# A change to a kernel

A Trainium2 kernel in raw Bass. Each change is traced through the code before it is run; then its result is given, and at the end why.

## The inputs

The reference program's inputs, by name, type and shape:

~~~text
x: float32 [16, 256, 256]
ctx_1024: float32 [16, 77, 256]
g_xattn: float32 [2]
g_ffn: float32 [2]
L0_xattn_Wq: float32 [256, 256]
L0_xattn_bq: float32 [256]
L0_xattn_Wk: float32 [256, 256]
L0_xattn_bk: float32 [256]
L0_xattn_Wv: float32 [256, 256]
L0_xattn_bv: float32 [256]
L0_xattn_Wo: float32 [256, 256]
L0_xattn_bo: float32 [256]
L0_ffn_w_gate: float32 [768, 256]
L0_ffn_w_up: float32 [768, 256]
L0_ffn_w_down: float32 [256, 768]
L1_xattn_Wq: float32 [256, 512]
L1_xattn_Wk: float32 [256, 512]
L1_xattn_Wv: float32 [256, 512]
L1_xattn_Wo: float32 [512, 256]
L1_xattn_bo: float32 [256]
L1_ffn_W_exp: float32 [256, 1024]
L1_ffn_b_exp: float32 [1024]
L1_ffn_up_weights: float32 [10, 512, 2, 2]
L1_ffn_up_bias: float32 [1024]
L1_ffn_down_weights: float32 [10, 512, 2, 2]
L1_ffn_W_con: float32 [1024, 256]
L1_ffn_b_con: float32 [256]
L1_ffn_down_bias: float32 [256]
~~~

## The kernel

This version passes the check below. Parts that the changes do not touch are left out, as marked.

~~~python
import math
from contextlib import ExitStack
import concourse.bass as bass
from concourse import mybir
F32 = mybir.dt.float32
F32R = mybir.dt.float32r
I16 = mybir.dt.int16
U16 = mybir.dt.uint16
ALU = mybir.AluOpType
ACT = mybir.ActivationFunctionType
AX = mybir.AxisListType
P = 128
D = 256
# ... lines 14 to 17 left out
S = 77
NT = B * TT
# ... lines 20 to 26 left out
HID1 = 1024
# ... lines 28 to 34 left out
def quantise_weights(dve, w, code, scale, i, k, step, done):
# ... lines 36 to 42 left out
    if k == 0:
        dve.tensor_reduce(scale[:, 0, :], flat, AX.X, ALU.max, apply_absolute_value=True).then_inc(step, 1)
    elif k == 1:
        dve.tensor_scalar(scale[:, 1, :], scale[:, 0, :], 1.0 / 7.0, TINY, ALU.mult, ALU.max).then_inc(step, 1)
    elif k == 2:
        dve.reciprocal(scale[:, 2, :], scale[:, 1, :]).then_inc(step, 1)
# ... lines 49 to 54 left out
def stacked_attention(nc, env, wqkv, wo, bq, bk, bv, gbias, gate, picks, ctx_t, x_in):
# ... lines 56 to 64 left out
    NG = TT * HEADS // 4
# ... lines 66 to 77 left out
    with ctx:
        def sb(name, shape, dt=F32):
            return ctx.enter_context(nc.sbuf_tensor(f"a0_{name}", shape, dt))
        def sem(name):
            sems.append(nc.alloc_semaphore(f"a0_{name}"))
            return sems[-1]
# ... lines 84 to 99 left out
        tg = sb("tg", [P, 1])
# ... lines 101 to 147 left out
        def ln_normalise(act, b):
            act.wait_ge(ln_nmr, b + 1)
            for t in range(TT):
                last = act.activation(xn[:, t, :], xtile(b, t), ACT.Identity, bias=nmr[:, t:t + 1],
                                      scale=rstd[:, t:t + 1])
# ... lines 153 to 159 left out
        with setup:
            def tmp(name, shape, dt=F32):
                return setup.enter_context(nc.sbuf_tensor(f"a0_{name}", shape, dt))
# ... lines 163 to 189 left out
            def _(sp):
# ... lines 191 to 200 left out
                sp.dma_start(gate_raw[:], gate).then_inc(small_in, 16)
# ... lines 202 to 227 left out
            def _(act):
                for n, cols in enumerate(W_PARTS):
                    act.wait_ge(w_in[n], 16)
                    act.activation(w_of["hi"][n], w_raw[:, :, cols], ACT.Copy).then_inc(w_rounded, 1)
                    if n == 0:
                        for i, (n0, nn) in enumerate(KN):
                            act.wait_ge(c_in[i], 16)
                            act.activation(c_hi[:, :, n0:n0 + nn], c_raw[:, :, n0:n0 + nn],
                                           ACT.Copy).then_inc(c_rounded, 1)
                act.wait_ge(o_in, 16)
                act.activation(wo_hi[:], wo_raw[:], ACT.Copy).then_inc(o_rounded, 1)
                act.wait_ge(small_in, 16 * N_SMALL)
                act.activation(tg[:], gate_raw[:], ACT.Tanh).then_inc(g_done, 1)
                act.wait_ge(cleared, 1)
                act.activation(pick[0:HEADS, :, :], pick_raw[:], ACT.Copy).then_inc(picked, 1)
# ... lines 243 to 330 left out
        FT = HID0 // P
# ... lines 332 to 498 left out
        def _(act):
            def step(what, b, par):
                if what == "xt":
                    act.wait_ge(xt_ready, b + 1)
                    act.activation(xt_hi[:].rearrange("p a b -> p (a b)"), T0[:, :], ACT.Copy).then_inc(xt_rounded, 1)
# ... lines 504 to 511 left out
                elif what == "mt":
                    act.wait_ge(mt_ready, b + 1)
                    act.activation(mt[0:HEADS, par, :], MX[0:HEADS, 0:T], ACT.Copy).then_inc(mt_copied, 1)
                elif what in ("s0", "s1", "s2", "s3", "s4", "s5", "s6", "s7"):
# ... lines 516 to 519 left out
                    act.activation(prob[0:S, n % 4, :, :].rearrange("p a b -> p (a b)"), (S0, S1)[n % 2][0:S, :],
                                   ACT.Exp, scale=SCALE).then_inc(probs, 1)
                elif what in ("p1", "p3", "p5", "p7"):
# ... lines 523 to 526 left out
                    act.activation(heads_out[:, quad % 2, :], PV[:, 0:T], ACT.Copy).then_inc(outs_copied, 1)
                elif what == "at0":
                    act.wait_ge(at_ready, b + 1)
                    act.activation(at_hi[:].rearrange("p a b -> p (a b)"), T1[:, :], ACT.Copy).then_inc(at_rounded, 1)
                elif what[:4] == "turn":
                    n = (b - FW_FROM) * 3 + int(what[4])
                    act.wait_ge(fw_turned, n + 1)
                    act.activation(FW_TURNS[n][1][0], T0[:, :], ACT.Copy).then_inc(fw_rounded, 1)
                elif what == "xn":
                    ln_normalise(act, b)
                elif what == "st2":
# ... lines 538 to 540 left out
                    for t in range(TT):
                        last = act.activation(xn2[:, t, :], xtile(b, t), ACT.Identity, bias=nmr2[:, t:t + 1],
                                              scale=rstd2[:, t:t + 1])
# ... lines 544 to 546 left out
        def _(dve):
            dve.sem_inc(x_updated, 1)
            def step(what, b, par):
# ... lines 550 to 583 left out
                elif what[:2] == "mx":
                    g = int(what[2])
                    t, k = g // (NG // TT), g % (NG // TT)
                    dve.wait_ge(mx_scores, b * NG + g + 1)
# ... lines 588 to 622 left out
        def _(pe):
            def step(what, b, par):
# ... lines 625 to 654 left out
                elif what[:2] == "mx":
# ... lines 656 to 662 left out
                    if not (isinstance(b, int) and b == 0 and g == 0):
                        pe.wait_ge(mx_taken, b * NG + g)
# ... lines 665 to 670 left out
                elif what == "mt":
                    pe.wait_ge(mx_taken, (b + 1) * NG)
# ... lines 673 to 744 left out
    for name, shape, _ in shapes:
# ... lines 746 to 748 left out
    for name, shape, dt in reversed(shapes):
# ... lines 750 to 759 left out
def late_attention(nc, env, gbias, gate):
# ... lines 761 to 766 left out
    NG = TT * HEADS // 4
# ... lines 768 to 782 left out
    with ctx:
        def sb(name, shape, dt=F32, side="left"):
            return ctx.enter_context(nc.sbuf_tensor(f"a1_{name}", shape, dt, side=side))
        def sem(name):
            sems.append(nc.alloc_semaphore(f"a1_{name}"))
            return sems[-1]
# ... lines 789 to 797 left out
        tg = sb("tg", [P, 1])
# ... lines 799 to 870 left out
        def _(sp):
# ... lines 872 to 906 left out
            sp.dma_start(nxt.v, nxt.w2_dram).then_inc(nxt.v_in, 16)
# ... lines 908 to 943 left out
        def _(act):
            def pick(n):
                act.activation(kb[:, n, :, 1, :, :], late["pick_raw"][:, :, :, 0:S], ACT.Copy).then_inc(picked, 1)
            def step(what, b, par):
                if what == "xn":
                    if isinstance(b, int) and b == 0:
                        act.dma_start(gate_raw[:], gate).then_inc(small_in, 16)
# ... lines 951 to 957 left out
                    for t in range(TT):
                        last = act.activation(xn[:, t, :], xtile(b, t), ACT.Identity, bias=nmr[:, t:t + 1],
                                              scale=rstd[:, t:t + 1])
# ... lines 961 to 963 left out
                elif what == "xt":
                    act.wait_ge(xt_ready, b + 1)
                    act.activation(xt_hi[:].rearrange("p a b -> p (a b)"), X0[:, :], ACT.Copy).then_inc(xt_rounded, 1)
                elif what in ("q0", "q1"):
# ... lines 968 to 978 left out
                    act.activation(q_hi[:, 2 * n:2 * n + 2, :].rearrange("p a b -> p (a b)"), (T0, X0)[n][:, :],
                                   ACT.Copy).then_inc(q_rounded, 1)
# ... lines 981 to 989 left out
                elif what == "mt":
                    if isinstance(b, int) and b == 0:
                        act.wait_ge(small_in, 32)
                        act.activation(tg[:], gate_raw[:], ACT.Tanh).then_inc(g_done, 1)
# ... lines 994 to 1002 left out
                elif what in ("s0", "s1", "s2", "s3"):
# ... lines 1004 to 1007 left out
                    act.activation(prob[0:S, n % 2, :, :].rearrange("p a b -> p (a b)"),
                                   (S0, S1)[n % 2][0:S, :], ACT.Exp, scale=SCALE).then_inc(probs, 1)
                elif what[:4] == "turn":
# ... lines 1011 to 1013 left out
                    act.activation(nxt.w1_hi[:, c, t0 * P:(t0 + 4) * P], turn_banks[n % 2][:, :],
                                   ACT.Copy).then_inc(nxt.w1_rounded, 1)
                elif what == "next_x":
# ... lines 1017 to 1019 left out
                    for c in range(DC):
                        act.wait_ge(nxt.xt_ready, c + 1)
                        act.activation(nxt.xt_hi[:, 0, c, :], turn_banks[c][:, :], ACT.Copy).then_inc(nxt.xt_rounded, 1)
                elif what == "next_w2":
                    act.wait_ge(nxt.small_in, 48)
                    act.activation(nxt.tg[:], nxt.tg[:], ACT.Tanh).then_inc(nxt.g_done, 1)
                    act.wait_ge(nxt.v_in, 16)
                    act.activation(nxt.w2_hi[:], nxt.v, ACT.Copy).then_inc(nxt.v_rounded, 1)
                    act.activation(warm[:], gate_raw[:], ACT.Gelu)
                elif what in ("at0", "at1"):
                    n = int(what[2])
                    act.wait_ge(at_ready, b * NP + n + 1)
                    act.activation(at_hi[:, 2 * n:2 * n + 2, :].rearrange("p a b -> p (a b)"), T1[:, :],
                                   ACT.Copy).then_inc(at_rounded, 1)
# ... lines 1034 to 1037 left out
        def _(dve):
            dve.sem_inc(x_updated, 1)
            def step(what, b, par):
# ... lines 1041 to 1058 left out
                elif what == "ln":
# ... lines 1060 to 1071 left out
                    if isinstance(b, int) and b == 2:
                        dve.wait_ge(g_done, 1)
                        dve.tensor_scalar(gb[:], bo_raw[:], tg[:, 0:1], None, ALU.mult).then_inc(gb_ready, 1)
# ... lines 1075 to 1128 left out
                elif what in ("mx0", "mx1", "mx2", "mx3"):
                    g = int(what[2])
                    t, h0 = g // (NG // TT), 4 * (g % (NG // TT))
                    dve.wait_ge(mx_scores, b * NG + g + 1)
# ... lines 1133 to 1154 left out
        def _(pe):
            def step(what, b, par):
# ... lines 1157 to 1167 left out
                elif what[:4] == "turn":
                    n = int(what[4])
                    c, t0 = nxt.TURNS[n]
                    if n == 0:
                        pe.wait_ge(nxt.u_in, 16)
                        pe.wait_ge(mx_taken, B * NG)
# ... lines 1174 to 1212 left out
                elif what in ("mx0", "mx1", "mx2", "mx3"):
# ... lines 1214 to 1223 left out
                    if not (isinstance(b, int) and b == 0 and g == 0):
                        pe.wait_ge(mx_taken, b * NG + g)
# ... lines 1226 to 1230 left out
                elif what == "mt":
                    pe.wait_ge(mx_taken, (b + 1) * NG)
# ... lines 1233 to 1297 left out
def quantised_ffn(nc, env, gate, butterfly):
    bf = butterfly
    xres, banks, ident = env["xres"], env["banks"], env["ident"]
    T0, T1, X0, X1, S0, S1, O0, O1 = banks
    FT = HID0 // P
# ... lines 1303 to 1305 left out
    with ctx:
        def sb(name, shape, dt=F32):
            return ctx.enter_context(nc.sbuf_tensor(f"f0_{name}", shape, dt))
        def sem(name):
            sems.append(nc.alloc_semaphore(f"f0_{name}"))
            return sems[-1]
        scales = sb("scales", [P, 5])
        codes = sb("codes", [P, 5])
        small = sb("small", [P, 6])
        unit = sb("unit", [P, 5])
        tg = sb("tg", [P, 1])
# ... lines 1317 to 1319 left out
        SX, SG, SU, S2, SO = range(5)
# ... lines 1321 to 1324 left out
        HT = HID1 // P
# ... lines 1326 to 1328 left out
        NG = 32
        GW = FT * NT * P // NG
        flat = hid[:].rearrange("p b f t -> p (b f t)")
        cmax = sb("cmax", [P, NG + 1 + FT * NT * P // 1024])
        x_dram = env["x_dram"]
        def gate_part(i):
            return flat[:, i * GW:(i + 1) * GW]
        w_all = env["first_ffn"].w_all
        w_hi, w_lo = w_all[:, :, 0, :, :], w_all[:, :, 1, :, :]
        spent = [w_all[:, net, :, :, :].rearrange("p a c n -> p (a c n)") for net in range(2)]
        NCH = 24
        CW = FT * NT * P // NCH
        NR = 3
# ... lines 1342 to 1352 left out
        def scale_steps(dve, k, n, done):
            ks = slice(k, k + n)
# ... lines 1355 to 1364 left out
            dve.tensor_tensor(codes[:, ks], small[:, 0:n], unit[:, ks], ALU.mult).then_inc(done, 1)
            dve.wait_ge(done, 5)
        def top_stage(pool, y, own, pair, net, i, multiplied, added, at):
            n = y.shape[2]
            r = 1 << i if net == 0 else HT >> (i + 1)
            pool.tensor_tensor(own, y, top_coef[:, net, i, 0, :].unsqueeze(2).to_broadcast([P, HT, n]), ALU.mult)
            yv, pv, cv = (x.rearrange("p (k two s) d -> p k two s d", two=2, s=r) for x in (
                y, pair, top_coef[:, net, i, 1, :].unsqueeze(2).to_broadcast([P, HT, n])))
            for half in range(2):
                if r == 1:
                    last = pool.tensor_tensor(pv[:, :, half, 0, :], yv[:, :, 1 - half, 0, :], cv[:, :, half, 0, :],
                                              ALU.mult)
                    continue
                for k in range(HT // (2 * r)):
                    last = pool.tensor_tensor(pv[:, k, half, :, :], yv[:, k, 1 - half, :, :], cv[:, k, half, :, :],
# ... lines 1380 to 1384 left out
        with ExitStack() as ph:
            def tmp(name, shape, dt=F32):
                return ph.enter_context(nc.sbuf_tensor(f"f0_{name}", shape, dt))
            sig = tmp("sig", [P, 2, GW])
            xn = sig[:].rearrange("p a n -> p (a n)")[:, 0:GTT * D].rearrange("p (t d) -> p t d", d=D)
            scode = tmp("scode", [P, 2, GW], U16)
            xcode = scode[:].rearrange("p a n -> p (a n)")[:, 0:GTT * D].bitcast(I16).rearrange("p (t d) -> p t d", d=D)
# ... lines 1392 to 1403 stand in the diff
            top_scode = tmp("top_scode", [P, 1], U16)
            x_scaled, x_coded, x_float, xt_ready, xt_rounded, xt_split = (sem(x) for x in (
                "x_scaled", "x_coded", "x_float", "xt_ready", "xt_rounded", "xt_split"))
            x_saved, x_back = ([sem(f"{x}{par}") for par in range(2)] for x in ("x_saved", "x_back"))
            prods, stored, g_maxed, u_maxed = (sem(x) for x in ("prods", "stored", "g_maxed", "u_maxed"))
            t_max, t_all, t_scale = sem("t_max"), sem("t_all"), sem("t_scale")
# ... lines 1410 to 1415 stand in the diff
            coef_in, z_in, z_mul, z_add, z_sent = (sem(x) for x in ("coef_in", "z_in", "z_mul", "z_add", "z_sent"))
            mm = [X0, X1, S0, S1, O0, O1]
            QW = D // 4
            z_top = ubuf[:].rearrange("p n t -> p (n t)").rearrange("p (t d) -> p t d", d=D)
            z_parts = gcode[:].rearrange("p n k -> p (n k)")[:, 0:4 * HT * QW].bitcast(F32).rearrange(
                "p (n t d) -> p n t d", n=2, d=QW)
            ORDER = [G - 2, G - 1] + list(range(G - 2))
# ... lines 1423 to 1427 left out
            def path(net, s):
                n = HT * (2 << s)
                at = 2 * LOWEST + net * n if s == LOW - 1 else net * LOWEST + n - 2 * HT
                return paths[:, at:at + n].rearrange("p (t m) -> p t m", t=HT)
            CHUNKS_AT = [FIRST_CHUNK + i * (GATES - FIRST_CHUNK) // NG for i in range(NG)]
            def chunks_after(u):
                return [i for i in range(NG) if CHUNKS_AT[i] == u]
            block = ph.enter_context(nc.Block())
            @block.vector
            def _(dve):
# ... lines 1438 to 1440 left out
                        dve.tensor_tensor(xt_lo[:, g % 2, c, :], (T0, T1)[c][:, :],
                                          xt_hi[:, g % 2, c, :].bitcast(F32), ALU.subtract).then_inc(xt_split, 1)
                def up_max(u):
                    dve.wait_ge(stored, GATES + u + 2)
# ... lines 1445 to 1455 stand in the diff
                dve.tensor_reduce(small[:, 4:5], env["amax_x"][:], AX.X, ALU.max).then_inc(x_max, 1)
                dve.wait_ge(x_all, 1)
                scale_steps(dve, SX, 1, x_scale)
                dve.tensor_scalar(x_step[:], env["rstd_all"][:], codes[:, SX:SX + 1], None, ALU.mult).then_inc(x_scaled, 1)
                dve.tensor_scalar(x_start[:], env["nmr_all"][:], codes[:, SX:SX + 1], None, ALU.mult).then_inc(x_scaled, 1)
# ... lines 1461 to 1478 left out
                dve.tensor_copy(unit[:, SG:SG + 1], scales[:, SX:SX + 1])
# ... lines 1480 to 1484 left out
                scale_steps(dve, SG, 1, t_scale)
                dve.tensor_scalar(unit[:, S2:S2 + 1], scales[:, SG:SG + 1], 1.0 / 65536, None, ALU.mult)
                dve.tensor_reduce(top[:], gmax[:, 0, :], AX.X, ALU.max).then_inc(topped, 1)
                dve.wait_ge(topped, 1)
                dve.tensor_scalar(top_code[:], top[:], codes[:, SG:SG + 1], None, ALU.mult).then_inc(top_coded, 1)
                for u in range(GATES):
                    if u % 2:
                        up_max(u - 1)
                    for i in chunks_after(u - 1):
                        gate(i)
                for i in chunks_after(GATES - 1):
                    gate(i)
# ... lines 1497 to 1499 left out
                dve.tensor_tensor(cmax[:, NG:NG + 1], top_code[:], top_scode[:], ALU.mult).then_inc(gated, 1)
            @block.tensor
            def _(pe):
# ... lines 1503 to 1513 left out
                def product(net, m, f, par):
                    if m >= 6:
                        pe.wait_ge(stored, m - 5)
                    for c in range(DC):
                        cols = slice(f * P, (f + 1) * P)
                        last = three_passes(nc, mm[m % 6][:, :], w_hi[:, net, c, cols], w_lo[:, net, c, cols],
# ... lines 1520 to 1539 left out
            def _(act):
                def encode(g, tiles=GTT):
                    if g > 0:
                        act.wait_ge(x_float, g)
                    for t in range(tiles):
                        n = g * GTT + t
                        last = act.activation(xcode[:, t, :], xres[:, n, :], ACT.Identity, bias=x_start[:, n:n + 1],
                                              scale=x_step[:, n:n + 1])
                    last.then_inc(x_coded, 1)
                def cast(g, tiles=GTT):
# ... lines 1550 to 1552 left out
                    act.activation(xn[:, 0:tiles, :], xcode[:, 0:tiles, :], ACT.Copy).then_inc(x_float, 1)
                def turned(g):
                    if g >= 2:
                        act.wait_ge(x_saved[g % 2], 32 * (g // 2))
                    for c in range(DC):
# ... lines 1558 to 1575 stand in the diff
                act.wait_ge(x_half, 2)
                encode(1)
                turned(0)
                cast(1)
                for g in range(G):
                    for f in range(FT):
# ... lines 1582 to 1584 left out
                            encode(g + 2)
                        if f == 4 and g + 2 < G:
                            cast(g + 2)
                        if g == PATH_GROUP and f == 0:
                            act.wait_ge(blocks_stored, 16)
# ... lines 1590 to 1595 stand in the diff
                    m = GATES + u
                    act.wait_ge(prods, m + 1)
                    if u >= NU:
                        act.wait_ge(u_sent[u % NU], 16 * (u // NU))
                        act.wait_ge(u_maxed, (u - NU) // 2 + 1)
                    act.activation(ubuf[:, u % NU, :], mm[m % 6][:, :], ACT.Copy).then_inc(stored, 1)
                    if u == FIRST_CHUNK - 1:
                        act.wait_ge(t_scale, 5)
                        gate_code(0)
                    if u == FIRST_CHUNK + 1:
                        act.wait_ge(top_coded, 1)
                        act.activation(top_sig[:], top_code[:], ACT.Sigmoid,
                                       scale=scales[:, SG:SG + 1]).then_inc(top_sigged, 1)
                    for i in chunks_after(u):
                        if i + 1 < NG:
# ... lines 1611 to 1613 left out
            def _(pool):
                pool.dma_start(top_coef[:], bf["top_coef"]).then_inc(coef_in, 16)
                pool.dma_start(z_top, bf["w_con"].rearrange("(t p) d -> p t d", p=P)).then_inc(z_in, 16)
                pool.wait_ge(paths_in, 16)
                for s in range(1, LOW):
                    for net in range(2):
                        if s > 1:
                            pool.wait_ge(composed[net], s - 1)
                        before = path(net, s - 1)
                        if net == 0:
                            now = path(net, s).rearrange("p t (b m) -> p t b m", b=2)
                            before = before.unsqueeze(2).to_broadcast([P, HT, 2, 1 << s])
                        else:
                            now = path(net, s).rearrange("p t (m b) -> p t m b", b=2)
                            before = before.unsqueeze(3).to_broadcast([P, HT, 1 << s, 2])
                        pool.tensor_tensor(now, before, now, ALU.mult).then_inc(composed[net], 1)
                stages = [(q, i) for q in range(4) for i in range(TOP)]
                pool.wait_ge(coef_in, 16)
                pool.wait_ge(z_in, 16)
# ... lines 1633 to 1642 stand in the diff
                            sp.wait_ge(composed[net], LOW - 1)
                        sp.dma_start(bf["blocks_dram"], paths[:, 2 * LOWEST:2 * LOWEST + 2 * HT * P]).then_inc(
                            blocks_stored, 16)
                    sp.wait_ge(xt_split, (g + 1) * DC)
                    for part, tile in enumerate((xt_hi, xt_lo)):
                        sp.dma_start(x_dram[g, part], tile[:, g % 2, :, :].bitcast(F32)).then_inc(x_saved[g % 2], 16)
                sp.wait_ge(z_add, 4 * TOP)
                sp.dma_start(bf["w2_dram"], z_top).then_inc(z_sent, 16)
# ... lines 1651 to 1664 left out
                for i in range(NR):
                    written = ORDER.index(i * CW // (2 * FT * T)) * FT + FT
# ... lines 1667 to 1673 left out
        blocks = sb("blocks", [P, 2, HT, P])
        blocks_in, y_in, z_in = sem("blocks_in"), sem("y_in"), sem("z_back")
        with ExitStack() as ph:
            def tmp(name, shape, dt=F32):
                return ph.enter_context(nc.sbuf_tensor(f"f0_{name}", shape, dt))
            ucode = tmp("ucode", [P, 2, CW], I16)
            gcode = tmp("g2code", [P, 2, CW], I16)
# ... lines 1681 to 1687 left out
            def act_codes(i):
                return i - sum(n < i for n in DVE_CODES)
            block = ph.enter_context(nc.Block())
            @block.sync
            def _(sp):
                def u_in(i):
                    before = i - NR
                    if before in DVE_CODES:
                        sp.wait_ge(u_coded, DVE_CODES.index(before) + 1)
                    else:
                        sp.wait_ge(ucoded, act_codes(before) + 1)
                    fetch_up(sp, i)
                for n in range(len(u_sent)):
# ... lines 1701 to 1718 stand in the diff
                        last = pe.matmul(unit_bank[n][:, (t - 2 * n) * D:(t - 2 * n + 1) * D], blocks[:, 0, t, :],
                                         y[:, t, 0:D], start=True, stop=True)
                    last.then_inc(unit_prod, 1)
                for t in range(HT):
                    last = pe.matmul(unit_bank[HT // 2][:, t:t + 1], blocks[:, 0, t, :], y[:, t, D:D + 1], start=True,
# ... lines 1724 to 1726 left out
            def _(act):
                def u_code(i):
                    act.wait_ge(u_back[i % NR], 16 * (i // NR + 1))
                    act.activation(ucode[:, i % 2, :], uback[i % NR], ACT.Identity,
                                   scale=codes[:, SU:SU + 1]).then_inc(ucoded, 1)
                def chunk(i):
# ... lines 1733 to 1736 left out
                    act.activation(gcode[:, i % 2, :], part(i), ACT.Identity, scale=minus[:, 0:1]).then_inc(g2coded, 1)
                def unit(n):
                    act.wait_ge(unit_prod, n + 1)
                    if n < HT // 2:
                        act.activation(y[:, 2 * n:2 * n + 2, 0:D],
                                       unit_bank[n][:, :].rearrange("p (t d) -> p t d", d=D), ACT.Copy)
                    else:
# ... lines 1744 to 1749 stand in the diff
                    if i >= UNITS_FROM:
                        unit(i - UNITS_FROM)
            @block.vector
            def _(dve):
                def o_max(i):
                    dve.wait_ge(multiplied, i + 1)
                    dve.tensor_reduce(cmax[:, NG + 1 + i:NG + 2 + i], part(i), AX.X, ALU.max,
                                      apply_absolute_value=True).then_inc(d_maxed, 1)
                dve.tensor_copy(unit[:, SU:SU + 1], scales[:, SX:SX + 1])
                dve.tensor_reduce(small[:, 5:6], cmax[:, 0:NG + 1], AX.X, ALU.max)
# ... lines 1760 to 1763 left out
                dve.tensor_scalar(minus[:], codes[:, S2:S2 + 1], -1.0, None, ALU.mult).then_inc(d_scale, 1)
                dve.tensor_tensor(unit[:, SO:SO + 1], scales[:, S2:S2 + 1], scales[:, SU:SU + 1], ALU.mult)
                for i in range(NCH):
                    if i in DVE_CODES:
                        dve.wait_ge(u_coded, DVE_CODES.index(i) + 1)
                    dve.wait_ge(g2coded, i + 1)
                    dve.tensor_tensor(part(i), gcode[:, i % 2, :], ucode[:, i % 2, :],
                                      ALU.mult).then_inc(multiplied, 1)
                    if i + 1 in DVE_CODES:
# ... lines 1773 to 1778 left out
                        dve.tensor_scalar(ucode[:, (i + 1) % 2, :], uback[(i + 1) % NR], codes[:, SU:SU + 1], None,
# ... lines 1780 to 1785 left out
        with ExitStack() as ph:
# ... lines 1787 to 1792 left out
            def v_rows(i):
                return slice(i * P, min((i + 1) * P, B * S))
# ... lines 1795 to 1803 left out
            ocode = ph.enter_context(nc.sbuf_tensor("f0_ocode", [P, 2, FT, T], I16))
# ... lines 1805 to 1813 left out
            v_stage = blocks[:].rearrange("p n t m -> p (n t m)")[:, 0:NSTAGE * HEADS * DV].rearrange(
# ... lines 1815 to 1831 left out
            def _(pool):
                pool.wait_ge(unit_out, HT // 2)
                pool.memset(v_stage[:, :, :, DV - 1:DV], 1.0).then_inc(v_ones, 1)
                for i in range(TOP):
                    pool.wait_ge(y_own, HT * (i + 1))
                    for k in range(2):
                        tiles = slice(k * HT // 2, (k + 1) * HT // 2)
# ... lines 1839 to 1856 left out
            def _(sp):
                cols = {"wq": slice(0, inner), "wk": slice(inner, 2 * inner), "wv": slice(2 * inner, 3 * inner)}
# ... lines 1859 to 1874 left out
                def fetch_values(half, stored):
# ... lines 1876 to 1879 left out
                    sp.dma_start(late["values"][0:S, bs, :, :].rearrange("p b h v -> p b (h v)"),
                                 late["v_dram"][bs.start * S:bs.stop * S, :].rearrange("(b s) n -> s b n", s=S),
                                 ).then_inc(late["values_in"][half], 16)
                sp.wait_ge(unit_out, HT // 2)
                sp.dma_start(bf["w2_dram"], z[:]).then_inc(z_stored, 16)
# ... lines 1885 to 1900 left out
                for i in range(NV):
                    save_values(i)
                    if i == 2:
# ... lines 1904 to 1906 left out
                        for a in range(2):
                            half = slice(a * P // 2, (a + 1) * P // 2)
                            sp.dma_start(late["kz0"][half, :, a, :].bitcast(F32),
                                         late["k_dram"][half, 0, :, 0:S]).then_inc(first.kz_in[0], 16)
                    if i == 3:
                        sp.wait_ge(y_add, 2 * TOP)
                        sp.dma_start(bf["w1_dram"], y[:]).then_inc(y_stored, 16)
# ... lines 1914 to 1920 left out
            def _(dve):
                dve.tensor_reduce(small[:, 4:5], cmax[:, NG + 1:NG + 1 + NCH], AX.X, ALU.max).then_inc(e_max, 1)
                dve.wait_ge(e_all, 1)
                scale_steps(dve, SO, 1, e_scale)
                dve.tensor_tensor(back[:], scales[:, SO:SO + 1], tg[:, 0:1], ALU.mult).then_inc(e_scale, 1)
# ... lines 1926 to 1998 left out
            def _(act):
                def hi(b):
# ... lines 2001 to 2003 left out
                    act.activation(o_hi[:, b % 2, :, :], ocode[:, b % 2, :, :], ACT.Copy).then_inc(o_rounded, 1)
                def round_context(n):
# ... lines 2006 to 2008 left out
                    act.activation(late["c_hi"][:, :, at], c_raw(n), ACT.Copy).then_inc(l_rounded["c"], 1)
                def round_late(name):
                    act.wait_ge(l_in[name], 16)
                    act.activation(late[f"{name}_hi"][:], raw_of(name), ACT.Copy).then_inc(l_rounded[name], 1)
                def round_key(n):
# ... lines 2014 to 2019 left out
                    act.activation(k_stage[:, n % 2, 0, 0:width], kv_banks[n % 4][:, 0:width],
                                   ACT.Copy).then_inc(k_rounded, 1)
                def move_values(i):
                    at = v_rows(i)
                    rows = slice(0, at.stop - at.start)
# ... lines 2025 to 2029 left out
                    act.activation(v_stage[rows, i % NSTAGE, :, 0:DV - 1],
                                   kv_banks[(NK + i) % 4][rows, :].rearrange("p (h v) -> p h v", h=HEADS),
                                   ACT.Copy).then_inc(v_done, 1)
                for n in range(HT // 2):
                    act.wait_ge(unit_prod, n + 1)
                    act.activation(z[:, 2 * n:2 * n + 2, :], kv_banks[n][:, :].rearrange("p (t d) -> p t d", d=D),
                                   ACT.Copy).then_inc(unit_out, 1)
# ... lines 2037 to 2040 left out
                def top(i, n):
                    t = n % HT
                    if n < HT:
                        if n == 0 and i > 0:
                            act.wait_ge(y_add, 2 * i)
                        act.activation(y_pair[:, t, :], y[:, t ^ (1 << i), :], ACT.Identity,
                                       scale=top_coef[:, 0, i, 1, t:t + 1]).then_inc(y_mul, 1)
                    else:
                        if n == HT:
                            act.wait_ge(y_mul, HT * (i + 1))
                        act.activation(y[:, t, :], y[:, t, :], ACT.Identity,
                                       scale=top_coef[:, 0, i, 0, t:t + 1]).then_inc(y_own, 1)
                for b in range(4, B + 2):
# ... lines 2054 to 2058 left out
                    if b == 16:
                        act.wait_ge(first.xt_ready, 1)
                        act.activation(xt_hi, T1[:, :].rearrange("p (c t) -> p c t", c=DC), ACT.Copy).then_inc(first.xt_rounded, 1)
# ... lines 2062 to 2076 left out
                    if b == 14:
                        act.wait_ge(first.ln_nmr, 1)
                        for t in range(TT):
                            last = act.activation(xn[:, t, :], xres[:, t, :], ACT.Identity,
                                                  bias=first.nmr[:, t:t + 1], scale=first.rstd[:, t:t + 1])
                        last.then_inc(first.ln_xn, 1)
                    i, half = (b - 4) // 3, (b - 4) % 3
                    if i < TOP and half < 2:
                        for n in range(half * HT, (half + 1) * HT):
                            top(i, n)
            @block.tensor
            def _(pe):
# ... lines 2089 to 2107 left out
                def key_product(n):
# ... lines 2109 to 2112 left out
                    for kc in range(DC):
                        at, cols = slice(b0 * S, (b0 + nb) * S), slice(c * P, (c + 1) * P)
# ... lines 2115 to 2118 left out
                def value_product(i):
                    at = v_rows(i)
                    pe.wait_ge(l_split["wv"], 1)
                    bank_free(NK + i)
                    for kc in range(DC):
                        last = three_passes(nc, kv_banks[(NK + i) % 4][0:at.stop - at.start, :], late["c_hi"][:, kc, at],
                                            late["c_lo"][:, kc, at], late["wv_hi"][:, kc, :], late["wv_lo"][:, kc, :],
                                            kc == 0, kc == DC - 1)
# ... lines 2127 to 2133 stand in the diff
                    for t in range(2 * n, 2 * n + 2):
                        last = pe.matmul(kv_banks[n][:, (t - 2 * n) * D:(t - 2 * n + 1) * D], blocks[:, 1, t, :],
                                         z[:, t, :], start=True, stop=True)
                    last.then_inc(unit_prod, 1)
                for b in range(B):
# ... lines 2139 to 2157 left out
                for n in range(2):
                    for c in range(2):
                        cols = slice((2 * n + c) * P, (2 * n + c + 1) * P)
# ... lines 2161 to 2166 left out
class FirstFfn:
    def __init__(self, nc, stack):
        FT = HID0 // P
# ... lines 2170 to 2175 left out
        def sb(name, shape, dt=F32):
            return stack.enter_context(nc.sbuf_tensor(f"a1_{name}", shape, dt))
        def sem(name):
            self.sems.append(nc.alloc_semaphore(f"a1_{name}"))
            return self.sems[-1]
# ... lines 2181 to 2189 left out
class NextFfn:
    def __init__(self, nc, stack, h_banks, w1_dram, w2_dram, up_bias, out_bias, gate):
        self.sems = []
        def sb(name, shape, dt=F32):
            return stack.enter_context(nc.sbuf_tensor(f"f1_{name}", shape, dt))
        def sem(name):
            self.sems.append(nc.alloc_semaphore(f"f1_{name}"))
            return self.sems[-1]
        HT = HID1 // P
        self.w1_dram, self.w2_dram, self.up_bias, self.out_bias, self.gate = w1_dram, w2_dram, up_bias, out_bias, gate
# ... lines 2200 to 2202 left out
        self.w1_hi, self.w1_lo = sb("w1_hi", [P, DC, HID1], F32R), sb("w1_lo", [P, DC, HID1], F32R)
# ... lines 2204 to 2209 left out
        self.b1, self.ub, self.ob, self.tg = sb("b1", [P, HT]), sb("ub", [P, HT]), sb("ob", [P, 2, D]), sb("tg", [P, 1])
# ... lines 2211 to 2221 left out
def butterfly_ffn(nc, env, out):
    xres, banks, ident = env["xres"], env["banks"], env["ident"]
    T0, T1, X0, X1, S0, S1, O0, O1 = banks
    HT = HID1 // P
# ... lines 2226 to 2228 left out
    with ctx:
        def sb(name, shape, dt=F32):
            return ctx.enter_context(nc.sbuf_tensor(f"f1_{name}", shape, dt))
        def sem(name):
            sems.append(nc.alloc_semaphore(f"f1_{name}"))
            return sems[-1]
        nxt = env["next"]
        w1_hi, w1_lo, w2_hi, w2_lo, b1, tg, ob = (nxt.w1_hi, nxt.w1_lo, nxt.w2_hi, nxt.w2_lo, nxt.b1, nxt.tg, nxt.ob)
# ... lines 2237 to 2275 left out
        def _(dve):
            def xtile(g, t):
                return xres[:, bass.ds(g * GTT + t, 1), :].rearrange("p o d -> p (o d)")
            def step(what, n, g, par):
                if what == "ln":
                    if isinstance(g, int) and g < 2:
                        if g == 0:
                            dve.tensor_scalar(gb[:], ob[:, 0, :], tg[:, 0:1], None, ALU.mult).then_inc(gb_ready, 1)
# ... lines 2284 to 2333 left out
        def _(act):
            def step(what, n, g, par):
                if what == "x":
                    for c in range(DC):
                        act.wait_ge(xt_ready, g * DC + c + 1)
                        act.activation(xt_hi[:, par, c, :], (T0, T1)[c][:, :], ACT.Copy).then_inc(xt_rounded, 1)
# ... lines 2340 to 2392 left out
def build(nc, a, out):
    with ExitStack() as ctx:
        env = {"banks": [ctx.enter_context(nc.psum_tensor(f"bank{n}", [P, 512], F32)) for n in range(8)],
               "x_dram": nc.dram_tensor("x_spill", (NT * P // GT - 2, 2, P, DC, GT), F32, kind="Internal").ap(),
               "u_dram": nc.dram_tensor("u_spill", (P, B, HID0 // P, T), F32, kind="Internal").ap()}
        env["ffn_weights"] = {name: a[name] for name in ("w_gate", "w_up", "w_down")}
        butterfly = {name: a[name] for name in ("top_coef", "low_paths", "w_con", "w_exp_t")}
        butterfly["blocks_dram"] = nc.dram_tensor("blocks_spill", (P, 2 * HID1), F32, kind="Internal").ap()
        butterfly["w1_dram"] = nc.dram_tensor("w1_spill", (P, HID1 // P, D + 1), F32, kind="Internal").ap()
        butterfly["w2_dram"] = nc.dram_tensor("w2_spill", (P, HID1 // P, D), F32, kind="Internal").ap()
        for name, shape in (("xres", [P, NT, D]), ("ident", [P, P]), ("nmr_all", [P, NT]),
                            ("rstd_all", [P, NT]), ("amax_x", [P, B])):
# ... lines 2405 to 2459 left out
        row = np.arange(P)[:, None]
# ... lines 2461 to 2479 left out
    chunk, beside, row, tile = np.ix_(range(2), range(2), range(16), range(4))
# ... lines 2481 to 2514 left out
~~~

## The check

Each version is built for the chip and then run in the instruction-level simulator with its race detector on. The run must end, and the outputs must be finite and agree with the reference within bounds. A version can fail by a data race, a semaphore race, a deadlock, NaN or inf, wrong values, a read of memory that it has not written, or a refusal by the build. The simulator fills memory that was never written with NaN and refuses most reads of bytes that still belong to an earlier tile.

## Change 1, to the kernel above

~~~diff
--- before.py
+++ after.py
@@ -1392,12 +1392,17 @@
             xt_hi = tmp("xt_hi", [P, 2, DC, GT], F32R)
             xt_lo = tmp("xt_lo", [P, 2, DC, GT], F32R)
             NU = 4
+            NC = 4
             GATES = G * FT
+            ACT_CODES = list(range(0, NG, 4))
+            ACT_SIGMA = list(range(2, NG, 4))
+            def before(those, i):
+                return sum(n < i for n in those)
             ubuf = tmp("ubuf", [P, NU, GT])
             gmax = tmp("gmax", [P, 2, GATES // 2])
             x_step = tmp("x_step", [P, NT])
             x_start = tmp("x_start", [P, NT])
-            gcode = tmp("gcode", [P, 3, GW], I16)
+            gcode = tmp("gcode", [P, NC, GW], I16)
             top = tmp("top", [P, 1])
             top_code = tmp("top_code", [P, 1], I16)
             top_sig = tmp("top_sig", [P, 1])
@@ -1410,6 +1415,7 @@
             gcoded, sig_ready, scoded, gated = (sem(x) for x in ("gcoded", "sig_ready", "scoded", "gated"))
             topped, top_coded, top_sigged, top_scoded = (sem(x) for x in ("topped", "top_coded", "top_sigged", "top_scoded"))
             x_half = sem("x_half")
+            pool_gcoded, act_scoded = sem("pool_gcoded"), sem("act_scoded")
             paths_in, blocks_stored = sem("paths_in"), sem("blocks_stored")
             composed = [sem(f"composed{net}") for net in range(2)]
             g_in, x_max, x_all, x_scale = sem("g_in"), sem("x_max"), sem("x_all"), sem("x_scale")
@@ -1445,11 +1451,16 @@
                     dve.tensor_reduce(amax[:, 1, u // FT, u % FT:u % FT + 2], ubuf[:, u % NU:u % NU + 2, :], AX.X,
                                       ALU.max, apply_absolute_value=True).then_inc(u_maxed, 1)
                 def gate(i):
-                    dve.wait_ge(sig_ready, i + 1)
-                    dve.tensor_scalar(scode[:, i % 2, :], sig[:, i % 2, :], 65536.0, None,
-                                      ALU.mult).then_inc(scoded, 1)
-                    dve.wait_ge(scoded, i + 1)
-                    dve.tensor_tensor_reduce(out=gate_part(i), in0=gcode[:, i % 3, :], in1=scode[:, i % 2, :],
+                    if i in ACT_SIGMA:
+                        dve.wait_ge(act_scoded, ACT_SIGMA.index(i) + 1)
+                    else:
+                        dve.wait_ge(sig_ready, i + 1)
+                        if i >= 2:
+                            dve.wait_ge(gated, i - 1)
+                        dve.tensor_scalar(scode[:, i % 2, :], sig[:, i % 2, :], 65536.0, None,
+                                          ALU.mult).then_inc(scoded, 1)
+                        dve.wait_ge(scoded, i + 1 - before(ACT_SIGMA, i))
+                    dve.tensor_tensor_reduce(out=gate_part(i), in0=gcode[:, i % NC, :], in1=scode[:, i % 2, :],
                                              scale=-1.0, scalar=0.0, op0=ALU.mult, op1=ALU.max,
                                              accum_out=cmax[:, i:i + 1]).then_inc(gated, 1)
                 dve.memset(unit[:, SX:SX + 1], 1.0)
@@ -1558,18 +1569,30 @@
                         act.wait_ge(xt_ready, g * DC + c + 1)
                         act.activation(xt_hi[:, g % 2, c, :], (T0, T1)[c][:, :], ACT.Copy).then_inc(xt_rounded, 1)
                 def gate_code(i):
-                    if i >= 3:
-                        act.wait_ge(gated, i - 2)
-                    act.activation(gcode[:, i % 3, :], gate_part(i), ACT.Identity,
+                    if i not in ACT_CODES:
+                        return
+                    if i >= NC:
+                        act.wait_ge(gated, i + 1 - NC)
+                    act.activation(gcode[:, i % NC, :], gate_part(i), ACT.Identity,
                                    scale=codes[:, SG:SG + 1]).then_inc(gcoded, 1)
                 def sigmoid(i):
-                    act.wait_ge(gcoded, i + 1)
+                    if i in ACT_CODES:
+                        act.wait_ge(gcoded, ACT_CODES.index(i) + 1)
+                    else:
+                        act.wait_ge(pool_gcoded, i + 1 - before(ACT_CODES, i))
                     if i >= 2:
-                        act.wait_ge(scoded, i - 1)
-                    act.activation(sig[:, i % 2, :], gcode[:, i % 3, :], ACT.Sigmoid,
+                        if i - 2 in ACT_SIGMA:
+                            act.wait_ge(act_scoded, ACT_SIGMA.index(i - 2) + 1)
+                        else:
+                            act.wait_ge(scoded, i - 1 - before(ACT_SIGMA, i - 2))
+                    act.activation(sig[:, i % 2, :], gcode[:, i % NC, :], ACT.Sigmoid,
                                    scale=scales[:, SG:SG + 1]).then_inc(sig_ready, 1)
-                act.wait_ge(g_in, 16)
-                act.activation(tg[:], tg[:], ACT.Tanh)
+                    if i in ACT_SIGMA:
+                        act.wait_ge(sig_ready, i + 1)
+                        if i >= 2:
+                            act.wait_ge(gated, i - 1)
+                        act.activation(scode[:, i % 2, :], sig[:, i % 2, :], ACT.Copy,
+                                       scale=65536.0).then_inc(act_scoded, 1)
                 act.wait_ge(x_scaled, 2)
                 encode(0, GTT // 2)
                 cast(0, GTT // 2)
@@ -1590,6 +1613,7 @@
                         act.wait_ge(prods, g * FT + f + 1)
                         act.activation(hid[:, 2 * g:2 * g + 2, f, :],
                                        mm[(g * FT + f) % 6][:, :].rearrange("p (b t) -> p b t", t=T), ACT.Copy).then_inc(stored, 1)
+                act.wait_ge(g_in, 16)
                 act.activation(warm[:], tg[:], ACT.Sigmoid)
                 act.wait_ge(z_sent, 16)
                 for u in range(GATES):
@@ -1633,10 +1657,18 @@
                 for n, (q, i) in enumerate(stages):
                     top_stage(pool, z_top[:, :, q * QW:(q + 1) * QW], z_parts[:, 0, :, :], z_parts[:, 1, :, :], 1, i,
                               z_mul, z_add, n)
+                pool.wait_ge(t_scale, 5)
+                for i in range(NG):
+                    if i in ACT_CODES:
+                        continue
+                    if i >= NC:
+                        pool.wait_ge(gated, i + 1 - NC)
+                    pool.tensor_scalar(gcode[:, i % NC, :], gate_part(i), codes[:, SG:SG + 1], None,
+                                       ALU.mult).then_inc(pool_gcoded, 1)
             @block.sync
             def _(sp):
+                sp.dma_start(tg[:], gate).then_inc(g_in, 16)
                 sp.dma_start(paths, bf["low_paths"]).then_inc(paths_in, 16)
-                sp.dma_start(tg[:], gate).then_inc(g_in, 16)
                 for g in range(G - 2):
                     if g == PATH_GROUP - 2:
                         for net in range(2):
@@ -1701,18 +1733,23 @@
                     sp.wait_ge(u_sent[n], 16 * GATES // len(u_sent))
                 for i in range(NR, NCH):
                     u_in(i)
-                    if i == 5:
-                        sp.dma_start(blocks[:].rearrange("p n t m -> p (n t m)"), bf["blocks_dram"]).then_inc(blocks_in, 16)
-                    if i == 7:
-                        sp.dma_start(y[:], bf["w_exp_t"].rearrange("(t p) d -> p t d", p=P)).then_inc(y_in, 16)
-                    if i == 9:
-                        sp.dma_start(z[:], bf["w2_dram"]).then_inc(z_in, 16)
+                    if i in (8, 10):
+                        net = (i - 8) // 2
+                        sp.dma_start(blocks[:, net, :, :].rearrange("p t m -> p (t m)"),
+                                     bf["blocks_dram"][:, net * HID1:(net + 1) * HID1]).then_inc(blocks_in, 16)
+                    if i in (12, 14):
+                        half = slice((i - 12) // 2 * HT // 2, ((i - 12) // 2 + 1) * HT // 2)
+                        sp.dma_start(y[:, half, :], bf["w_exp_t"].rearrange("(t p) d -> p t d", p=P)[:, half, :],
+                                     ).then_inc(y_in, 16)
+                    if i in (16, 18):
+                        half = slice((i - 16) // 2 * HT // 2, ((i - 16) // 2 + 1) * HT // 2)
+                        sp.dma_start(z[:, half, :], bf["w2_dram"][:, half, :]).then_inc(z_in, 16)
             @block.tensor
             def _(pe):
                 pe.wait_ge(d_max, 1)
                 spread_max(pe, 2, d_all)
-                pe.wait_ge(blocks_in, 16)
-                pe.wait_ge(y_in, 16)
+                pe.wait_ge(blocks_in, 32)
+                pe.wait_ge(y_in, 32)
                 pe.wait_ge(multiplied, UNITS_FROM - 1)
                 for n in range(HT // 2):
                     for t in range(2 * n, 2 * n + 2):
@@ -1744,6 +1781,7 @@
                         act.activation(y[:, :, D], unit_bank[n][:, 0:HT], ACT.Copy)
                 for n in range(len(u_sent)):
                     act.wait_ge(u_sent[n], 16 * GATES // len(u_sent))
+                act.activation(tg[:], tg[:], ACT.Tanh)
                 act.wait_ge(d_scale, 6)
                 for i in range(NCH):
                     chunk(i)
@@ -2127,7 +2165,7 @@
                     last.then_inc(v_sum, 1)
                 pe.wait_ge(e_max, 1)
                 spread_max(pe, 1, e_all)
-                pe.wait_ge(z_in, 16)
+                pe.wait_ge(z_in, 32)
                 for n in range(HT // 2):
                     if n == HT // 2 - 1:
                         pe.wait_ge(e_scale, 1)
~~~

### Trace

1. Diff in order.
 - `NC = 4`, lists `ACT_CODES` (0,4,..,28) and `ACT_SIGMA` (2,6,..,30), helper `before`; `gcode` goes from 3 to 4 slots.
 - New semaphores `pool_gcoded`, `act_scoded`.
 - DVE `gate`: skips its scode for `ACT_SIGMA`, adds a wait on `gated`, indexes gcode by `i % NC`.
 - ACT `gate_code` and `sigmoid`: new waits, and a Copy into `scode` for `ACT_SIGMA`. The start loses its `g_in` wait and Tanh of `tg`.
 - ACT before `warm`: `g_in` wait added.
 - Pool: loop writing gcode for chunks outside `ACT_CODES`.
 - SP: `tg` DMA first.
 - Second block: `blocks`, `y`, `z` loaded in halves at i = 8/10, 12/14, 16/18; PE waits become 32; Tanh of `tg` arrives there; the third block's `z_in` wait becomes 32.

2. Names. Does `before = path(net, s - 1)` in the Pool function hide the helper? It makes `before` local to that function, but the new Pool loop calls only `gated, i + 1 - NC` and tests `i in ACT_CODES`. `u_in` has its own local too. `gate` and `sigmoid` see the helper. Closed.

3. gcode slots. `ACT_CODES` chunks always land in slot 0, Pool's in slots 1, 2, 3. Reuse: chunk 4 waits `gated >= 1`, gate(0) done; chunk 5 waits 2, gate(1) done; chunk 31 waits 28, gate(27) done. The other reader, sigmoid(i-4), finished before gate(i-4) could start. Each slot is freed by the right count.

4. Pool counts. Pool order is 1,2,3,5,6,7. `pool_gcoded, i + 1 - before(ACT_CODES, i)`: i=1 gives 1, i=3 gives 3, i=5 gives 4, i=31 gives 32-8=24, the total number of Pool chunks. `gcoded` uses index+1: i=28 gives 8. Each semaphore has one incrementing engine, so an exact count means an exact chunk.

5. Does Pool read what is ready? `pool.wait_ge(t_scale, 5)` covers `codes[:, SG]`, whose write is the last increment in `scale_steps`. ACT's gate_code(0) already used the same wait for the hidden gates; the maxima behind that scale cover all of `hid`, though their lines are left out. DVE overwrites `gate_part(i)` only after `sig_ready` or `act_scoded`, which follow ACT's wait on `pool_gcoded`. The read-then-overwrite is ordered through ACT.

6. `z_parts` lives in the first 4*HT*QW = 2048 int16 of gcode (HT 8, QW 64). Could Pool's code overwrite parts still in use? Pool's own adds are the last users, and they precede on the same engine. The Trainium skill's GPSIMD page warns that consecutive Pool instructions are no barrier between cores, but each core serves its own 16 partitions here, and the operands stay on the same partitions. ACT's slot 0 write still comes after `act.wait_ge(z_sent, 16)`. Closed.

7. scode and sig. DVE scode order is 0,1,3,4,5,7. `scoded, i + 1 - before(ACT_SIGMA, i)`: i=3 gives 3, i=4 gives 4, i=31 gives 32-8=24. In sigmoid, i=3 waits scoded 2 (chunk 1); i=4 waits act_scoded 1 (chunk 2); i=5 waits 4-1=3 (chunk 3). Slot 0 of scode alternates writers: ACT chunk 2 waits `gated >= 1`, so gate(0) has read; DVE chunk 4 waits `gated >= 3`, so gate(2) has read. DVE gate(2) waits `act_scoded >= 1`. ACT's Copy waits its own `sig_ready` first. No pair remains open.

8. Deadlock in the gating. ACT sigmoid(i) now needs gate(i-2) for `ACT_SIGMA`. DVE's gate(i-2) at iteration u+1 can sit behind `up_max`, which needs the next store. The old code already made sigmoid(i) wait `scoded, i - 1`, which is inside gate(i-2), and gate_code(i+1) wait `gated, i - 1`. The new wait reaches the same DVE point. Pool waits only on gate(i-4) and its earlier z work, which ACT had already required through `z_sent`. No new cycle.

9. Legality. Pool reads SBUF fp32 with a [P,1] fp32 scalar and writes int16 in SBUF; no PSUM. ACT writes U16 from a Copy with scale. Could rounding differ? The passing code already mixes ACT and DVE for int16 codes. The Trainium skill does not say how ACT converts to unsigned 16, so this is a small residual risk, mostly at sigmoid close to 1.

10. `tg`. `warm` reads it after `act.wait_ge(g_in, 16)`, so it is loaded. Tanh is now in the second block on ACT; `back` reads `tg` in the third block, after that block ends. No printed line between reads the old tanh value. The earlier DMA only swaps with the paths DMA.

11. Half loads. i=12: slice(0, 4); i=14: slice(4, 8); z the same. Blocks net 0 and 1 take 1024 columns each, equal to HT*P. Both halves count 16, and 32 is the full sum, so two DMAs sharing a semaphore do no harm; the DMA page's warning concerns partial counts.

12. Does the later y load deadlock against units? ACT calls `unit(i - UNITS_FROM)` for i up to 23, and PE produces HT//2+1 = 5 `unit_prod` counts, so UNITS_FROM is 19 for the indices to end at 4. y's second half issues after u_in(14), which needs chunk 11 coded; ACT reaches that long before chunk 19. PE's wait `multiplied, 18` agrees. No cycle. z's last half follows u_in(18), which needs chunk 15, and PE waits for it in the next block.

13. Space grows by one slot, GW int16. With NCH·CW = NG·GW and FT about 6, GW is 768, thus 1536 bytes; the total cannot be formed.

14. Weighing: the riskiest new access is the shared slot 0 of `scode` between ACT and DVE, closed by `act.wait_ge(gated, i - 1)` and `dve.wait_ge(gated, i - 1)`. Remaining risk is unseen space and ACT's U16 conversion. The forecast is a pass.

Verdict before the run: it passes the check (chance of passing: 83 in 100).

### Result

The version passed the check. It also gave the right result on a Trainium2 chip.

## Why change 1 passed

A near version failed with a data race:

~~~text
RaceCondition: Single-core race (core 0)
WRITE(f0_scode) without proper synchronization with prior op READ(f0_scode) which is DVE instruction #637, but this WRITE is only synchronized with DVE instructions through #636.
Prior Instruction I-4295 : DVE TENSOR_TENSOR_REDUCE_MULT_MAX wait:S[f0_scoded]>=2 out=[dt.float32@f0_hid_set+768:[[24576, 128], [1, 768]], dt.float32@f0_cmax_set+1:[[57, 128], [1, 1]]] in=[dt.int16@f0_gcode_set+768:[[3072, 128], [1, 768]], dt.uint16@f0_scode_set+768:[[1536, 128], [1, 768]], 0, -1] isa_opcode=174 verify=True op_name=TENSOR_TENSOR_REDUCE_MULT_MAX rd1_en=True subdim=0 shape=CustomDveShape.TTSS imm2=0.0 row=1 perf_max=0 stateful=False 
[cut]
~~~

From that version to this one:

~~~diff
--- before.py
+++ after.py
@@ -1456,4 +1456,6 @@
                     else:
                         dve.wait_ge(sig_ready, i + 1)
+                        if i >= 2:
+                            dve.wait_ge(gated, i - 1)
                         dve.tensor_scalar(scode[:, i % 2, :], sig[:, i % 2, :], 65536.0, None,
                                           ALU.mult).then_inc(scoded, 1)
~~~

The weak place is slot 1 of `scode`, which only DVE writes in the gating.

In the kernel before the change, every chunk had a DVE `tensor_scalar` and then `dve.wait_ge(scoded, i + 1)`. Before chunk i was written, gate(i-1) had waited for a `tensor_scalar` that stands behind the reduce of chunk i-2 on DVE's in-order queue.

Chunks in `ACT_SIGMA` skip that pair. Around chunk 2, DVE issues reduce(1), reduce(2), then the `tensor_scalar` of chunk 3. Its `sig_ready` wait leads to `scoded` 2, which is `tensor_scalar`(1), and no wait reaches reduce(1).

The near version's message fits. The prior reader waits `S[f0_scoded]>=2`, reads `f0_scode_set+768` and writes `f0_cmax_set+1`, so it is reduce(1), #637; the write is synchronized only through #636, likely `tensor_scalar`(1). The writer is not named; likely it is chunk 3's `tensor_scalar`.

The added `dve.wait_ge(gated, i - 1)` asks 2 at i=3, so reduce(1) has completed. By the code it matters at 3, 7, ..., 31.

The deciding rule comes from the message, read with the code: between a DVE read and a later DVE overwrite of the same bytes, the checker wants a wait that covers the read, or an explicit drain. The near version's result on a chip is not run.

The trace in hindsight. The forecast was right. Step 7 decided it, but tests only slot 0, whose writers alternate; its "No pair remains open" skips slot 1, where 1, 3, 5 are all DVE.

Step 14 is false: "shared slot 0" is not the place the DVE line protects; it is slot 1, offset 768 in the message. For chunk 4 in slot 0, the wait for `scoded` 3 in gate(3) already covers reduce(2).

Step 8 is false in "Pool waits only on gate(i-4) and its earlier z work": `pool.wait_ge(t_scale, 5)` stands there too, though no cycle follows.

Step 10 is false in "No printed line between reads the old tanh value": `act.activation(warm[:], tg[:], ACT.Sigmoid)` read it before the change and now reads the raw gate, but no printed line uses `warm` afterwards.

Step 6 closes on the order of Pool's own queue, which is the kind of argument that the message rejects for DVE; no printed Pool line waits on `z_add`, and the end of `top_stage` is left out, so the printed code does not settle that point.

Step 12's 19 is inferred and step 13's 768 was a guess; the message's 1536 and 3072 confirm 768. The result settles step 9's conversion doubt and step 13's space for this kernel.

To carry over. When some trips of a double-buffered loop move a producing instruction to another engine, check each slot for the overwrites whose ordering came from the removed instruction's own completion wait, including slots whose writer did not change.
